# A change to a kernel

A Trainium2 kernel in Tile for eight cores. Each change is traced through the code before it is run; then its result is given, and at the end why.

## The reference

~~~python
import numpy as np
import jax
import jax.numpy as jnp
def _softmax(x, axis=-1):
    return jax.nn.softmax(x, axis=axis)
def _gelu(x):
    return jax.nn.gelu(x, approximate=True)
def _silu(x):
    return jax.nn.silu(x)
def _sigmoid(x):
    return jax.nn.sigmoid(x)
def _layernorm(x, axis=-1, eps=1e-05):
    m = jnp.mean(x, axis=axis, keepdims=True)
    v = jnp.var(x, axis=axis, keepdims=True)
    return (x - m) / jnp.sqrt(v + eps)
def _scatter_add(tgt, idx, src, axis=0):
    return tgt.at[idx].add(src)
def _segment_sum(src, seg, n):
    return jax.ops.segment_sum(src, seg, n)
kernel_name = 'mk_prb_d1_jaxref_r4_c44b06'
def setup_float32(seed: int=0):
    np.random.seed(seed)
    _w = jnp.asarray
    def _L0_attn_setup():
        import jax, jax.numpy as jnp
        import numpy as np
        B, T, D = (4, 512, 256)
        H, Dh = (16, 64)
        key = jax.random.key(0)
        ks = jax.random.split(key, 5)
        std_qkv = float(np.sqrt(2.0 / (Dh * D)))
        std_o = float(np.sqrt(2.0 / (D * Dh)))
        return {'x': jax.random.normal(ks[0], (B, T, D), dtype=jnp.float32), 'W_Q': jax.random.normal(ks[1], (H, Dh, D), dtype=jnp.float32) * std_qkv, 'b_Q': jnp.zeros((H, Dh), dtype=jnp.float32), 'W_K': jax.random.normal(ks[2], (H, Dh, D), dtype=jnp.float32) * std_qkv, 'b_K': jnp.zeros((H, Dh), dtype=jnp.float32), 'W_V': jax.random.normal(ks[3], (H, Dh, D), dtype=jnp.float32) * std_qkv, 'b_V': jnp.zeros((H, Dh), dtype=jnp.float32), 'W_O': jax.random.normal(ks[4], (H, D, Dh), dtype=jnp.float32) * std_o, 'b_O': jnp.zeros((D,), dtype=jnp.float32)}
    _L0_attn_in = _L0_attn_setup()
    def _L0_ffn_setup():
        import jax, jax.numpy as jnp
        import numpy as np
        E, K, H, I, SI = (32, 8, 256, 128, 512)
        CAP = 512
        LIMIT = 7.0
        SCALE = 2.5
        B, S = (2, 512)
        key = jax.random.key(0)
        ks = jax.random.split(key, 8)
        s = 0.02
        return {'hidden_states': jax.random.normal(ks[0], (B, S, H), jnp.float32), 'router_weight': jax.random.normal(ks[1], (E, H), jnp.float32) * s, 'e_score_correction_bias': jnp.zeros((E,), jnp.float32), 'gate_up_proj': jax.random.normal(ks[2], (E, 2 * I, H), jnp.float32) * s, 'down_proj': jax.random.normal(ks[3], (E, H, I), jnp.float32) * s, 'shared_gate': jax.random.normal(ks[4], (SI, H), jnp.float32) * s, 'shared_up': jax.random.normal(ks[5], (SI, H), jnp.float32) * s, 'shared_down': jax.random.normal(ks[6], (H, SI), jnp.float32) * s}
    _L0_ffn_in = _L0_ffn_setup()
    _d = {'L0_attn_x': _L0_attn_in['x'], 'L0_attn_W_Q': _L0_attn_in['W_Q'], 'L0_attn_b_Q': _L0_attn_in['b_Q'], 'L0_attn_W_K': _L0_attn_in['W_K'], 'L0_attn_b_K': _L0_attn_in['b_K'], 'L0_attn_W_V': _L0_attn_in['W_V'], 'L0_attn_b_V': _L0_attn_in['b_V'], 'L0_attn_W_O': _L0_attn_in['W_O'], 'L0_attn_b_O': _L0_attn_in['b_O'], 'L0_ffn_router_weight': _L0_ffn_in['router_weight'], 'L0_ffn_e_score_correction_bias': _L0_ffn_in['e_score_correction_bias'], 'L0_ffn_gate_up_proj': _L0_ffn_in['gate_up_proj'], 'L0_ffn_down_proj': _L0_ffn_in['down_proj'], 'L0_ffn_shared_gate': _L0_ffn_in['shared_gate'], 'L0_ffn_shared_up': _L0_ffn_in['shared_up'], 'L0_ffn_shared_down': _L0_ffn_in['shared_down']}
    _x0 = _d['L0_attn_x']
    _d['L0_attn_x'] = jax.random.normal(jax.random.fold_in(jax.random.key(0), 1), (2, 2048, 256), dtype=_x0.dtype)
    del _x0
    return _d
def reference_float32(L0_attn_x, L0_attn_W_Q, L0_attn_b_Q, L0_attn_W_K, L0_attn_b_K, L0_attn_W_V, L0_attn_b_V, L0_attn_W_O, L0_attn_b_O, L0_ffn_router_weight, L0_ffn_e_score_correction_bias, L0_ffn_gate_up_proj, L0_ffn_down_proj, L0_ffn_shared_gate, L0_ffn_shared_up, L0_ffn_shared_down):
    def _L0_attn_ref(x, W_Q, b_Q, W_K, b_K, W_V, b_V, W_O, b_O):
        import jax, jax.numpy as jnp
        import numpy as np
        B, T, D = (4, 512, 256)
        H, Dh = (16, 64)
        Q = jnp.einsum('btd,hkd->bthk', x, W_Q) + b_Q
        K = jnp.einsum('btd,hkd->bthk', x, W_K) + b_K
        V = jnp.einsum('btd,hkd->bthk', x, W_V) + b_V
        d_head = W_Q.shape[1]
        scores = jnp.einsum('bqhk,bshk->bhqs', Q, K) / jnp.sqrt(jnp.asarray(d_head, x.dtype))
        attn = jax.nn.softmax(scores, axis=-1)
        out_h = jnp.einsum('bhqs,bshk->bqhk', attn, V)
        return jnp.einsum('bqhk,hdk->bqd', out_h, W_O) + b_O
    def _L0_ffn_ref(hidden_states, router_weight, e_score_correction_bias, gate_up_proj, down_proj, shared_gate, shared_up, shared_down):
        import jax, jax.numpy as jnp
        import numpy as np
        E, K, H, I, SI = (32, 8, 256, 128, 512)
        CAP = 512
        LIMIT = 7.0
        SCALE = 2.5
        B, S = (2, 512)
        b, s, _ = hidden_states.shape
        T = b * s
        x = hidden_states.reshape(T, H)
        logits = x.astype(jnp.float32) @ router_weight.astype(jnp.float32).T
        scores = jax.nn.sigmoid(logits)
        _, idx = jax.lax.top_k(scores + e_score_correction_bias, K)
        w = jnp.take_along_axis(scores, idx, axis=1)
        w = w / (w.sum(-1, keepdims=True) + 1e-20) * SCALE
        e_flat = idx.reshape(-1)
        onehot = jax.nn.one_hot(e_flat, E, dtype=jnp.int32)
        pos = jnp.cumsum(onehot, axis=0) - onehot
        pos = jnp.take_along_axis(pos, e_flat[:, None], axis=1)[:, 0]
        keep = pos < CAP
        slot = jnp.where(keep, e_flat * CAP + pos, E * CAP)
        tok = jnp.arange(T * K) // K
        buf = jnp.zeros((E * CAP + 1, H), x.dtype).at[slot].set(x[tok])
        xe = buf[:E * CAP].reshape(E, CAP, H)
        gu = jnp.einsum('ech,eoh->eco', xe, gate_up_proj)
        g, u = (gu[..., :I], gu[..., I:])
        g = jnp.minimum(g, LIMIT)
        u = jnp.clip(u, -LIMIT, LIMIT)
        h = jax.nn.silu(g) * u
        ye = jnp.einsum('eci,ehi->ech', h, down_proj)
        yp = ye.reshape(E * CAP, H)[jnp.minimum(slot, E * CAP - 1)]
        yp = jnp.where(keep[:, None], yp, 0.0) * w.reshape(-1)[:, None]
        routed = jax.ops.segment_sum(yp, tok, num_segments=T).reshape(b, s, H)
        shared = jax.nn.silu(hidden_states @ shared_gate.T) * (hidden_states @ shared_up.T) @ shared_down.T
        return routed + shared
    x = L0_attn_x
    xn = _layernorm(x, axis=-1)
    x = x + _L0_attn_ref(xn, L0_attn_W_Q, L0_attn_b_Q, L0_attn_W_K, L0_attn_b_K, L0_attn_W_V, L0_attn_b_V, L0_attn_W_O, L0_attn_b_O) + _L0_ffn_ref(xn, L0_ffn_router_weight, L0_ffn_e_score_correction_bias, L0_ffn_gate_up_proj, L0_ffn_down_proj, L0_ffn_shared_gate, L0_ffn_shared_up, L0_ffn_shared_down)
    return x
_drawn_inputs = setup_float32
def setup_float32(seed=0):
    import zlib
    import numpy as np
    out = dict(_drawn_inputs(seed))
    spreads = {'L0_attn_b_Q': (0.0, 2.0),
     'L0_attn_b_K': (0.0, 2.0),
     'L0_attn_b_V': (0.0, 2.0),
     'L0_attn_b_O': (0.0, 1.339),
     'L0_ffn_e_score_correction_bias': (0.0, 0.8)}
    factors = {'L0_attn_W_Q': 42.611,
     'L0_attn_W_K': 34.998,
     'L0_attn_W_V': 36.1,
     'L0_ffn_router_weight': 8.0,
     'L0_ffn_gate_up_proj': 8.0,
     'L0_ffn_down_proj': 8.0,
     'L0_ffn_shared_gate': 8.0,
     'L0_ffn_shared_up': 8.0,
     'L0_ffn_shared_down': 8.0}
    for name, (base, spread) in spreads.items():
        noise = np.random.default_rng([zlib.crc32(name.encode()), seed]).standard_normal(out[name].shape)
        drawn = base * np.exp(spread * noise) if base else spread * noise
        out[name] = jnp.asarray(drawn.astype(out[name].dtype))
    for name, factor in factors.items():
        out[name] = (out[name] * factor).astype(out[name].dtype)
    return out
def setup_inputs():
    return {k: jnp.asarray(v).astype(jnp.bfloat16) for k, v in setup_float32(0).items()}
def reference(**inputs):
    out = reference_float32(**{k: v.astype(jnp.float32) for k, v in inputs.items()})
    return jax.tree.map(lambda v: v.astype(jnp.bfloat16), out)
~~~

## The kernel

This version passes the check below.

~~~python
import numpy as np
import ml_dtypes
import concourse.bass as bass
import concourse.tile as tile
from concourse import mybir
from concourse.kernels.custom_comms.mesh import (
    tile_mesh_allgather_device,
    tile_mesh_alltoall_device,
    tile_mesh_reducescatter_device,
)
BF = mybir.dt.bfloat16
F32 = mybir.dt.float32
I32 = mybir.dt.int32
ALU = mybir.AluOpType
ACTF = mybir.ActivationFunctionType
AX = mybir.AxisListType
GROUPS = [list(range(8))]
ROW = 288
ONES2 = float(np.array([0x3F803F80], np.uint32).view(np.float32)[0])
def input_shard_spec():
    heads = ("core_b", "hbm")
    every = ("core_a", "core_b", "hbm")
    return {
        "L0_attn_W_Q": (heads, None, None),
        "L0_attn_W_K": (heads, None, None),
        "L0_attn_W_V": (heads, None, None),
        "L0_attn_b_Q": (heads, None),
        "L0_attn_b_K": (heads, None),
        "L0_ffn_gate_up_proj": (every, None, None),
        "L0_ffn_down_proj": (every, None, None),
    }
def _consts():
    bf = ml_dtypes.bfloat16
    p = np.arange(128)
    ident = np.eye(128)
    same = (p[:, None] // 64) == (p[None, :] // 64)
    tri = (same & (p[:, None] <= p[None, :])).astype(np.float32)
    e = p // 32
    pre = ((e[:, None] == e[None, :]) & (p[:, None] < p[None, :])).astype(np.float32)
    alle = (e[:, None] == e[None, :]).astype(np.float32)
    cbf = np.stack([ident, tri, pre, alle], axis=1).astype(bf)
    j = (p % 32) // 8
    r = p % 8
    base = r * 8 + j * 2
    cf = np.zeros((128, 28), np.float32)
    cf[:, 0] = base
    cf[:, 1] = base + 1
    cf[:, 2] = 4096 + p
    cf[:, 4:20] = (np.arange(16)[None, :] % 4) * 128 + p[:, None]
    for k in range(4):
        cf[:, 20 + k] = e == k
        cf[:, 24 + k] = -1.0 * (e == k)
    return cbf, cf
def kernel(tc: tile.TileContext, ins: dict, outs: list) -> None:
    nc = tc.nc
    out = outs[0]
    x = ins["L0_attn_x"]
    cbf_np, cf_np = _consts()
    cbf_d = nc.inline_tensor(cbf_np, name="cbf_const")
    cf_d = nc.inline_tensor(cf_np, name="cf_const")
    tab_mine = nc.dram_tensor("tab_mine", [512, ROW], BF)
    tab_all = nc.dram_tensor("tab_all", [4096, ROW], BF)
    part_d = nc.dram_tensor("part_d", [4096 + 128, 256], BF)
    rout_d = nc.dram_tensor("rout_d", [512, 256], BF)
    from contextlib import ExitStack
    ctx = ExitStack()
    sb = ctx.enter_context(tc.sbuf_pool(name="sb", bufs=1))
    wk = ctx.enter_context(tc.sbuf_pool(name="wk", bufs=2))
    pp = ctx.enter_context(tc.psum_pool(name="pp", bufs=1))
    ET = mybir.EngineType
    def ps_s():
        return pp.tile([128, 512], F32, name="ps_s", tag="s", bufs=5)
    def ps_r(dt=F32, n=512):
        return pp.tile([128, n], dt, name="ps_r", tag="r", bufs=3)
    ps_st = ps_mi = ps_r
    with ctx, nc.allow_non_contiguous_dma(reason="small loads"), tc.manual_schedule(
        engines={ET.PE, ET.Activation, ET.DVE, ET.Pool, ET.SP}
    ):
        def load_T(eng, name, src, rows, cols):
            t = sb.tile([128, cols // 128, rows], BF, name=name)
            eng.dma_start_transpose(out=t[:], in_=src)
            return t
        pid = nc.sync.partition_id()
        xf = x.rearrange("b t d -> (b t) d")
        xt = []
        for c in range(4):
            t = sb.tile([128, 4, 256], BF, name=f"xt{c}")
            nc.sync.dma_start(
                out=t[:],
                in_=xf[bass.ds(pid // 4 * 2048 + c * 512, 512), :].rearrange("(t p) d -> p t d", p=128),
            )
            xt.append(t)
        wkT = load_T(nc.scalar, "wkT", ins["L0_attn_W_K"].rearrange("h k d -> (h k) d"), 256, 256)
        wqT = load_T(nc.scalar, "wqT", ins["L0_attn_W_Q"].rearrange("h k d -> (h k) d"), 256, 256)
        wvT = load_T(nc.scalar, "wvT", ins["L0_attn_W_V"].rearrange("h k d -> (h k) d"), 256, 256)
        cb = sb.tile([128, 4, 128], BF, name="cb")
        nc.gpsimd.dma_start(out=cb[:], in_=cbf_d[:, :, :])
        ident, tri, pre_m, alle = cb[:, 0, :], cb[:, 1, :], cb[:, 2, :], cb[:, 3, :]
        bqk = sb.tile([128, 4], BF, name="bqk")
        nc.gpsimd.dma_start(out=bqk[:, 2:4], in_=ins["L0_attn_b_K"].rearrange("(a h) k -> (h k) a", a=2))
        nc.gpsimd.dma_start(out=bqk[:, 0:2], in_=ins["L0_attn_b_Q"].rearrange("(a h) k -> (h k) a", a=2))
        pidg = nc.gpsimd.partition_id()
        xo = sb.tile([128, 4, 256], BF, name="xo")
        for b in range(2):
            nc.sync.dma_start(
                out=xo[b * 64:(b + 1) * 64, :, :],
                in_=x[b, :, :].rearrange("(j r p) d -> r p j d", r=8, p=64)[bass.ds(pid, 1), :, :, :].rearrange("r p j d -> (r p) j d"),
            )
        cf = sb.tile([128, 28], F32, name="cf")
        nc.sync.dma_start(out=cf[:], in_=cf_d[:, :])
        eb = sb.tile([128, 32], BF, name="eb")
        nc.sync.dma_start(out=eb[:], in_=ins["L0_ffn_e_score_correction_bias"][:].unsqueeze(0).broadcast_to([128, 32]))
        rwT = load_T(nc.sync, "rwT", ins["L0_ffn_router_weight"][:, :], 32, 256)
        wo_n = sb.tile([128, 2, 16, 64], BF, name="wo_n")
        for dt_ in range(2):
            nc.sync.dma_start(
                out=wo_n[:, dt_, :, :],
                in_=ins["L0_attn_W_O"][:, dt_ * 128:(dt_ + 1) * 128, :].rearrange("h d k -> d h k"),
            )
        sgT = load_T(nc.sync, "sgT", ins["L0_ffn_shared_gate"][:, :], 512, 256)
        suT = load_T(nc.sync, "suT", ins["L0_ffn_shared_up"][:, :], 512, 256)
        sdT = load_T(nc.sync, "sdT", ins["L0_ffn_shared_down"][:, :], 256, 512)
        guT = load_T(nc.sync, "guT", ins["L0_ffn_gate_up_proj"].rearrange("e o h -> (e o) h"), 1024, 256)
        dnT = load_T(nc.sync, "dnT", ins["L0_ffn_down_proj"].rearrange("e h i -> (e h) i"), 1024, 128)
        woT = sb.tile([128, 8, 256], BF, name="woT")
        for dt_ in range(2):
            nc.sync.dma_start_transpose(
                out=woT[:, :, dt_ * 128:(dt_ + 1) * 128],
                in_=wo_n[:, dt_, :, :].rearrange("p h k -> p (h k)"),
            )
        bv = sb.tile([128, 8], BF, name="bv")
        nc.sync.dma_start(out=bv[:], in_=ins["L0_attn_b_V"].rearrange("(a h) k -> (h k) a", a=8))
        bo = sb.tile([128, 256], BF, name="bo")
        nc.sync.dma_start(out=bo[:], in_=ins["L0_attn_b_O"][:].unsqueeze(0).broadcast_to([128, 256]))
        wz = sb.tile([128, 512], BF, name="wz")
        nc.gpsimd.memset(wz[:], 0.0)
        def warm_pe(n, w=512):
            for _ in range(n):
                for k in range(2):
                    ps = ps_s()
                    nc.tensor.matmul(out=ps[:, 0:w], lhsT=wz[:, 0:128], rhs=wz[:, 0:w], start=True, stop=True)
        warm_pe(10)
        QA = [sb.tile([128, 2048], BF, name=f"QA{h}") for h in range(4)]
        KA = [sb.tile([128, 2048], BF, name=f"KA{h}") for h in range(4)]
        V = sb.tile([128, 16, 4, 65], BF, name="V")
        for h in range(4):
            lo = (1 - h % 2) * 64
            nc.vector.memset(QA[h][lo:lo + 64, :].bitcast(F32), 0.0)
            nc.gpsimd.memset(KA[h][lo:lo + 64, :].bitcast(F32), ONES2)
        mcols = [sb.tile([128, 128], BF, name=f"mcol{k}") for k in range(6)]
        for t in mcols:
            nc.gpsimd.memset(t[:], 0.0)
        nc.gpsimd.memset(V[:, :, :, 64:65], 1.0)
        zt = sb.tile([128, 256], BF, name="zt")
        nc.gpsimd.memset(zt[:], 0.0)
        nc.sync.dma_start(
            out=part_d[:, :].rearrange("(n p) c -> p n c", p=128),
            in_=zt[:].unsqueeze(1).broadcast_to([128, 33, 256]),
        )
        iota5 = sb.tile([128, 512], F32, name="iota5")
        nc.gpsimd.iota(iota5[:], [[1, 512]], base=0, channel_multiplier=0, allow_small_or_imprecise_dtypes=True)
        warm = sb.tile([128, 1], F32, name="warm")
        nc.vector.memset(warm[:], 1.0)
        eps = sb.tile([128, 1], F32, name="eps")
        nc.vector.memset(eps[:], 1e-5)
        nc.scalar.activation(out=warm[:], in_=warm[:], func=ACTF.Sqrt)
        bqf = sb.tile([128, 4], F32, name="bqf")
        bq8 = sb.tile([128, 2], F32, name="bq8")
        nc.gpsimd.tensor_copy(out=bqf[:], in_=bqk[:])
        nc.gpsimd.tensor_scalar(out=bq8[:], in0=bqf[:, 0:2], scalar1=0.125, scalar2=None, op0=ALU.mult)
        def ln_stats(src, nm):
            st = wk.tile([128, 4, 6], F32, name=f"st_{nm}", tag="lnst")
            mv = sb.tile([128, 4, 2], F32, name=f"mv_{nm}")
            for i in range(4):
                nc.vector.bn_stats(out=st[:, i, :], in_=src[:, i, :])
            for i in range(4):
                nc.vector.bn_aggr(out=mv[:, i, :], in_=st[:, i, :])
            rs = sb.tile([128, 4], F32, name=f"rs_{nm}")
            nc.scalar.activation(out=rs[:], in_=mv[:, :, 1], func=ACTF.Sqrt, bias=eps[:, 0:1])
            return mv, rs
        xnT = [sb.tile([128, 2, 512], BF, name=f"xnT{c}") for c in range(4)]
        def ln_chunk(c, mv, rs):
            nc.vector.reciprocal(out=rs[:], in_=rs[:])
            xn = wk.tile([128, 4, 256], BF, name="xn")
            for i in (2, 0, 3, 1):
                (nc.gpsimd if i >= 2 else nc.vector).tensor_scalar(
                    out=xn[:, i, :], in0=xt[c][:, i, :], scalar1=mv[:, i, 0:1], scalar2=rs[:, i:i + 1],
                    op0=ALU.subtract, op1=ALU.mult,
                )
            pt = ps_st(BF, 1024)
            for dt_ in range(2):
                for i in range(4):
                    nc.tensor.transpose(
                        out=pt[:, dt_ * 512 + i * 128: dt_ * 512 + (i + 1) * 128],
                        in_=xn[:, i, dt_ * 128:(dt_ + 1) * 128], identity=ident,
                    )
            return pt
        def kq_mm(ps, wT, c, pr):
            for dt_ in range(2):
                nc.tensor.matmul(
                    out=ps, lhsT=wT[:, dt_, pr * 128:(pr + 1) * 128], rhs=xnT[c][:, dt_, :],
                    start=dt_ == 0, stop=dt_ == 1,
                )
        def k_evac(ps, c, pr):
            for par in range(2):
                rows = slice(par * 64, par * 64 + 64)
                nc.scalar.activation(
                    out=KA[2 * pr + par][rows, c * 512:(c + 1) * 512], in_=ps[rows], func=ACTF.Identity,
                    bias=bqf[rows, 2 + pr:3 + pr], scale=1.0,
                )
        def q_evac(ps, c, pr):
            for par in range(2):
                rows = slice(par * 64, par * 64 + 64)
                nc.scalar.activation(
                    out=QA[2 * pr + par][rows, c * 512:(c + 1) * 512], in_=ps[rows], func=ACTF.Identity,
                    bias=bq8[rows, pr:pr + 1], scale=0.125,
                )
        def k_pair(c, pr):
            ps = ps_mi()
            kq_mm(ps[:], wkT, c, pr)
            k_evac(ps[:], c, pr)
        def q_pair(c, pr):
            ps = ps_mi()
            kq_mm(ps[:], wqT, c, pr)
            q_evac(ps[:], c, pr)
        def v_half(c, hf, ps):
            for k in range(2):
                i = hf * 2 + k
                for dt_ in range(2):
                    nc.tensor.matmul(
                        out=ps[:, k * 256:(k + 1) * 256], lhsT=xnT[c][:, dt_, i * 128:(i + 1) * 128],
                        rhs=wvT[:, dt_, :], start=dt_ == 0, stop=dt_ == 1,
                    )
            nc.scalar.activation(
                out=V[:, c * 4 + hf * 2:c * 4 + hf * 2 + 2, :, 0:64],
                in_=ps.rearrange("p (t h k) -> p t h k", t=2, h=4), func=ACTF.Copy,
            )
        stages = [(c, pr) for c in range(4) for pr in range(2)]
        items = [(s, qt) for s in range(8) for qt in range(4)]
        NI = len(items)
        mxs = {}
        def unit(t, kc):
            s, qt = items[t]
            c, pr = stages[s]
            q0 = c * 512 + qt * 128
            if kc == 0:
                mxs[t] = wk.tile([128, 2, 4], F32, name="mx", bufs=6)
            ps = [ps_s(), ps_s()]
            for k in range(2):
                h = 2 * pr + (1 - k)
                rows = slice((1 - k) * 64, (1 - k) * 64 + 64)
                nc.tensor.matmul(
                    out=ps[k][:], lhsT=QA[h][rows, q0:q0 + 128], rhs=KA[h][rows, kc * 512:(kc + 1) * 512],
                    start=True, stop=True,
                )
            for k in range(2):
                nc.vector.tensor_reduce(out=mxs[t][:, k, kc:kc + 1], in_=ps[k][:], axis=AX.X, op=ALU.max)
        def fin_max(t):
            s, qt = items[t]
            c, pr = stages[s]
            q0 = c * 512 + qt * 128
            mc = mcols[t % 6]
            nc.vector.tensor_reduce(
                out=mc[:].rearrange("p (a b) -> p a b", a=2)[:, :, 0], in_=mxs[t][:], axis=AX.X, op=ALU.max, negate=True)
        def fin_pe(t):
            s, qt = items[t]
            c, pr = stages[s]
            q0 = c * 512 + qt * 128
            pt = ps_mi(BF, 128)
            nc.tensor.transpose(out=pt[:], in_=mcols[t % 6][:], identity=ident)
            nc.scalar.activation(out=QA[2 * pr][64:65, q0:q0 + 128], in_=pt[64:65, :], func=ACTF.Copy)
            nc.scalar.activation(out=QA[2 * pr + 1][0:1, q0:q0 + 128], in_=pt[0:1, :], func=ACTF.Copy)
        sts = {}
        avs = {}
        pts = {}
        Ons = {}
        def st_step(g):
            t, k = divmod(g, 8)
            s, qt = items[t]
            c, pr = stages[s]
            h = 2 * pr + k // 4
            q0 = c * 512 + qt * 128
            ps = ps_st()
            for m in range(4):
                kt = (k % 4) * 4 + m
                nc.tensor.matmul(
                    out=ps[:, m * 128:(m + 1) * 128], lhsT=KA[h][:, kt * 128:(kt + 1) * 128],
                    rhs=QA[h][:, q0:q0 + 128], start=True, stop=True,
                )
            pt = wk.tile([128, 512], BF, name="pt", bufs=12)
            nc.scalar.activation(out=pt[:], in_=ps[:], func=ACTF.Exp)
            pts[g] = pt
        def av_burst(j, steps=range(4)):
            t, par = divmod(j, 2)
            s, qt = items[t]
            c, pr = stages[s]
            h = 2 * pr + par
            if steps[0] == 0:
                avs[j] = ps_r(F32, 65)
            av = avs[j]
            for i in steps:
                pt = pts.pop(4 * j + i)
                for m in range(4):
                    kt = i * 4 + m
                    nc.tensor.matmul(
                        out=av[:], lhsT=pt[:, m * 128:(m + 1) * 128], rhs=V[:, kt, h, :],
                        start=kt == 0, stop=kt == 15,
                    )
            if steps[-1] == 3:
                av_fin(t, par, avs.pop(j))
        a2a_src = [sb.tile([128, 8, 64], BF, name=f"a2s{s}") for s in range(8)]
        a2a_dst = [sb.tile([128, 8, 64], BF, name=f"a2d{s}") for s in range(8)]
        avcs = {}
        def av_fin(t, par, av):
            s, qt = items[t]
            if par == 0:
                avcs[t] = wk.tile([128, 2, 65], F32, name="avc")
            avc = avcs[t]
            nc.scalar.activation(out=avc[:, par, :], in_=av[:], func=ACTF.Copy)
            if par == 0:
                return
            rl = wk.tile([128, 2], F32, name="rl")
            nc.vector.reciprocal(out=rl[:], in_=avc[:, :, 64])
            if qt == 0:
                Ons[s] = wk.tile([128, 4, 2, 64], BF, name="On")
            nc.gpsimd.tensor_tensor(
                out=Ons[s][:, qt, :, :], in0=avc[:, :, 0:64],
                in1=rl[:].unsqueeze(2).broadcast_to([128, 2, 64]), op=ALU.mult,
            )
        def a2a(s):
            pt = ps_mi(BF, 512)
            On = Ons.pop(s)
            for qt in range(4):
                nc.tensor.transpose(
                    out=pt[:, qt * 128:(qt + 1) * 128], in_=On[:, qt, :, :].rearrange("p a b -> p (a b)"), identity=ident)
            nc.scalar.activation(out=a2a_src[s][:].rearrange("p r t -> p (r t)"), in_=pt[:], func=ACTF.Copy)
            tile_mesh_alltoall_device(tc, a2a_dst[s][:], a2a_src[s][:], replica_groups=GROUPS)
        sh = {}
        xnf = wk.tile([128, 4, 256], F32, name="xnf", tag="ev")
        tab = sb.tile([128, 4, ROW], BF, name="tab")
        xlo = sb.tile([128, 4, 256], BF, name="xlo")
        xoT = sb.tile([128, 2, 512], BF, name="xoT")
        xlT = sb.tile([128, 2, 512], BF, name="xlT")
        mr = sb.tile([128, 8, 16], BF, name="mr")
        pre = sb.tile([128, 4, 256], F32, name="pre")
        def own_ln():
            mv, rs = stat
            nc.vector.reciprocal(out=rs[:], in_=rs[:])
            for i in range(4):
                nc.gpsimd.tensor_scalar(
                    out=xnf[:, i, :], in0=xo[:, i, :], scalar1=mv[:, i, 0:1], scalar2=rs[:, i:i + 1],
                    op0=ALU.subtract, op1=ALU.mult,
                )
            nc.gpsimd.tensor_copy(out=tab[:, :, 0:256], in_=xnf[:])
            nc.gpsimd.tensor_tensor(out=xlo[:], in0=xnf[:], in1=tab[:, :, 0:256], op=ALU.subtract)
        def own_T(src, dst):
            pt = ps_mi(BF, 1024)
            for dt_ in range(2):
                for i in range(4):
                    nc.tensor.transpose(
                        out=pt[:, dt_ * 512 + i * 128: dt_ * 512 + (i + 1) * 128],
                        in_=src[:, i, dt_ * 128:(dt_ + 1) * 128], identity=ident,
                    )
            nc.scalar.activation(out=dst[:].rearrange("p a t -> p (a t)"), in_=pt[:], func=ACTF.Copy)
        def router():
            plg = ps_mi(F32, 128)
            for i in range(4):
                n = 0
                for src in (xoT, xlT):
                    for dt_ in range(2):
                        nc.tensor.matmul(
                            out=plg[:, i * 32:(i + 1) * 32], lhsT=src[:, dt_, i * 128:(i + 1) * 128],
                            rhs=rwT[:, dt_, :], start=n == 0, stop=n == 3,
                        )
                        n += 1
            sc = sb.tile([128, 4, 32], F32, name="sc")
            nc.scalar.activation(out=sc[:].rearrange("p a b -> p (a b)"), in_=plg[:], func=ACTF.Tanh, scale=0.5)
            nc.gpsimd.tensor_scalar(out=sc[:], in0=sc[:], scalar1=0.5, scalar2=0.5, op0=ALU.mult, op1=ALU.add)
            scb = sb.tile([128, 4, 32], F32, name="scb")
            nc.gpsimd.tensor_tensor(out=scb[:], in0=sc[:], in1=eb[:].unsqueeze(1).broadcast_to([128, 4, 32]), op=ALU.add)
            mx8 = sb.tile([128, 4, 8], F32, name="mx8")
            for i in range(4):
                nc.vector.max(out=mx8[:, i, :], in_=scb[:, i, :])
            msk = sb.tile([128, 4, 32], F32, name="msk")
            for i in range(4):
                nc.gpsimd.tensor_scalar(out=msk[:, i, :], in0=scb[:, i, :], scalar1=mx8[:, i, 7:8], scalar2=None, op0=ALU.is_ge)
            mk = sb.tile([128, 8, 4, 4], BF, name="mk")
            nc.gpsimd.tensor_copy(out=mk[:], in_=msk[:].rearrange("p j (s e) -> p s j e", s=8))
            wt = sb.tile([128, 4, 32], F32, name="wt")
            nc.gpsimd.tensor_tensor(out=wt[:], in0=sc[:], in1=msk[:], op=ALU.mult)
            sh["wt"] = wt
            tile_mesh_alltoall_device(tc, mr[:], mk[:].rearrange("p s j e -> p s (j e)"), replica_groups=GROUPS)
        def router2():
            wt = sh.pop("wt")
            wsum = sb.tile([128, 4], F32, name="wsum")
            nc.vector.tensor_reduce(out=wsum[:], in_=wt[:], axis=AX.X, op=ALU.add)
            nc.vector.tensor_scalar(out=wsum[:], in0=wsum[:], scalar1=1e-20, scalar2=0.4, op0=ALU.add, op1=ALU.mult)
            nc.vector.reciprocal(out=wsum[:], in_=wsum[:])
            nc.gpsimd.tensor_tensor(out=tab[:, :, 256:288], in0=wt[:], in1=wsum[:].unsqueeze(2).broadcast_to([128, 4, 32]), op=ALU.mult)
            nc.sync.dma_start(out=tab_mine[:, :].rearrange("(j p) f -> p j f", p=128), in_=tab[:])
            tile_mesh_allgather_device(tc, tab_all[:, :], tab_mine[:, :], replica_groups=GROUPS)
        hs = sb.tile([128, 4, 512], BF, name="hs")
        xb = sb.tile([128, 4, 256], F32, name="xb")
        def sh_bias():
            bvb = sb.tile([128, 8, 128], BF, name="bvb")
            nc.gpsimd.tensor_copy(out=bvb[:], in_=bv[:].unsqueeze(2).broadcast_to([128, 8, 128]))
            sh["bvb"] = bvb
        def sh_bias2():
            bias_o = sb.tile([128, 256], F32, name="bias_o")
            bvb = sh.pop("bvb")
            ps = ps_mi(F32, 256)
            for k in range(8):
                nc.tensor.matmul(out=ps[:], lhsT=bvb[:, k, :], rhs=woT[:, k, :], start=k == 0, stop=k == 7)
            nc.vector.tensor_tensor(out=bias_o[:], in0=ps[:], in1=bo[:], op=ALU.add)
            nc.gpsimd.tensor_tensor(out=xb[:], in0=xo[:], in1=bias_o[:].unsqueeze(1).broadcast_to([128, 4, 256]), op=ALU.add)
        def sh_gate(si):
            pg = ps_mi()
            for dt_ in range(2):
                nc.tensor.matmul(out=pg[:], lhsT=sgT[:, dt_, si * 128:(si + 1) * 128], rhs=xoT[:, dt_, :], start=dt_ == 0, stop=dt_ == 1)
            th = wk.tile([128, 512], BF, name="th2")
            nc.scalar.activation(out=th[:], in_=pg[:], func=ACTF.Tanh, scale=0.5)
            a = wk.tile([128, 512], BF, name="sa", tag="eg2")
            nc.scalar.activation(out=a[:], in_=pg[:], func=ACTF.Copy, scale=0.5)
            nc.gpsimd.tensor_tensor(out=th[:], in0=th[:], in1=a[:], op=ALU.mult)
            nc.gpsimd.tensor_tensor(out=a[:], in0=th[:], in1=a[:], op=ALU.add)
            sh[si] = a
        def sh_up(si):
            pu = ps_mi()
            for dt_ in range(2):
                nc.tensor.matmul(out=pu[:], lhsT=suT[:, dt_, si * 128:(si + 1) * 128], rhs=xoT[:, dt_, :], start=dt_ == 0, stop=dt_ == 1)
            u = wk.tile([128, 512], BF, name="eu")
            nc.scalar.activation(out=u[:], in_=pu[:], func=ACTF.Copy)
            nc.gpsimd.tensor_tensor(out=hs[:, si, :], in0=sh.pop(si)[:], in1=u[:], op=ALU.mult)
        def sh_down(i2):
            py = ps_mi()
            for k in range(2):
                i = i2 * 2 + k
                for si in range(4):
                    nc.tensor.matmul(out=py[:, k * 256:(k + 1) * 256], lhsT=hs[:, si, i * 128:(i + 1) * 128], rhs=sdT[:, si, :], start=si == 0, stop=si == 3)
            nc.vector.tensor_tensor(
                out=pre[:, i2 * 2:i2 * 2 + 2, :].rearrange("p a b -> p (a b)"), in0=py[:],
                in1=xb[:, i2 * 2:i2 * 2 + 2, :].rearrange("p a b -> p (a b)"), op=ALU.add)
        idx_g = sb.tile([128, 16], I32, name="idx_g")
        idx_s = sb.tile([128, 16], I32, name="idx_s")
        ext = sb.tile([128, 2, 68], BF, name="ext")
        cnt = sb.tile([128, 2], BF, name="cnt")
        lsb = sb.tile([128, 128], BF, name="lsb")
        ge = sb.tile([128, 2, 2, 512], BF, name="ge")
        exm = sb.tile([128, 2, 4, 2, 68], BF, name="exm")
        r16 = sb.tile([128, 16, 68], F32, name="r16")
        def pos1():
            mperm = sb.tile([128, 4, 4, 8], BF, name="mperm")
            nc.vector.tensor_copy(out=mperm[:], in_=mr[:].rearrange("p r (j e) -> p e j r", e=4))
            pl = ps_mi(F32, 128)
            nc.tensor.matmul(out=pl[:], lhsT=tri, rhs=mperm[:].rearrange("p e j r -> p (e j r)"), start=True, stop=True)
            nc.vector.tensor_copy(out=lsb[:], in_=pl[:])
        def pos2():
            plt = ps_mi(BF, 128)
            nc.tensor.transpose(out=plt[:], in_=lsb[:], identity=ident)
            nc.vector.tensor_copy(out=ext[:, :, 0:64], in_=plt[:].rearrange("p (b t) -> p b t", b=2))
            nc.vector.tensor_copy(out=cnt[:], in_=ext[:, :, 63])
        def pos3():
            pT = ps_mi(F32, 4)
            nc.tensor.matmul(out=pT[:, 0:2], lhsT=pre_m, rhs=cnt[:], start=True, stop=True)
            nc.tensor.matmul(out=pT[:, 2:3], lhsT=alle, rhs=cnt[:, 0:1], start=True, stop=True)
            ts = sb.tile([128, 4], F32, name="ts")
            nc.vector.tensor_copy(out=ts[:, 0:3], in_=pT[:, 0:3])
            nc.vector.tensor_tensor(out=ts[:, 1:2], in0=ts[:, 1:2], in1=ts[:, 2:3], op=ALU.add)
            te = sb.tile([128, 2], F32, name="te")
            nc.vector.tensor_tensor(out=te[:], in0=ts[:, 0:2], in1=cnt[:], op=ALU.add)
            tse = sb.tile([128, 2, 2], F32, name="tse")
            nc.vector.tensor_scalar(out=tse[:, 0, :], in0=ts[:, 0:2], scalar1=512.0, scalar2=None, op0=ALU.min)
            nc.vector.tensor_scalar(out=tse[:, 1, :], in0=te[:], scalar1=512.0, scalar2=None, op0=ALU.min)
            nc.vector.tensor_copy(out=ext[:, :, 64], in_=tse[:, 0, :])
            nc.vector.tensor_tensor(out=ext[:, :, 65], in0=tse[:, 0, :], in1=ext[:, :, 64], op=ALU.subtract)
            nc.vector.tensor_copy(out=ext[:, :, 66], in_=cf[:, 0:2])
            nc.vector.memset(ext[:, :, 67:68], 1.0)
            for a in range(2):
                for b in range(2):
                    nc.gpsimd.tensor_scalar(out=ge[:, a, b, :], in0=iota5[:], scalar1=tse[:, a, b:b + 1], scalar2=None, op0=ALU.is_ge)
        def pos4():
            for a in range(2):
                nc.gpsimd.tensor_tensor(
                    out=exm[:, a, :, :, :].rearrange("p e b f -> p e (b f)"),
                    in0=ext[:].rearrange("p b f -> p (b f)").unsqueeze(1).broadcast_to([128, 4, 136]),
                    in1=cf[:, 20 + 4 * a:24 + 4 * a].unsqueeze(2).broadcast_to([128, 4, 136]), op=ALU.mult)
        def pos5(e):
            pr = ps_mi(F32, 272)
            for k in range(4):
                n = 0
                for a in range(2):
                    for b in range(2):
                        nc.tensor.matmul(
                            out=pr[:, k * 68:(k + 1) * 68], lhsT=ge[:, a, b, k * 128:(k + 1) * 128], rhs=exm[:, a, e, b, :],
                            start=n == 0, stop=n == 3,
                        )
                        n += 1
            nc.scalar.activation(out=r16[:, e * 4:(e + 1) * 4, :].rearrange("p a b -> p (a b)"), in_=pr[:], func=ACTF.Copy)
        def pos6():
            cl = sb.tile([128, 16], F32, name="cl")
            nc.vector.tensor_tensor(out=cl[:], in0=cf[:, 4:20], in1=r16[:, :, 64], op=ALU.subtract)
            nc.vector.tensor_tensor(out=cl[:], in0=cl[:], in1=r16[:, :, 65], op=ALU.subtract)
            cmp = sb.tile([128, 16, 64], BF, name="cmp")
            nc.vector.tensor_tensor(out=cmp[:], in0=r16[:, :, 0:64], in1=cl[:].unsqueeze(2).broadcast_to([128, 16, 64]), op=ALU.is_le)
            tok = sb.tile([128, 16], F32, name="tok")
            nc.vector.tensor_reduce(out=tok[:], in_=cmp[:], axis=AX.X, op=ALU.add)
            nc.vector.scalar_tensor_tensor(out=tok[:], in0=r16[:, :, 66], scalar=64.0, in1=tok[:], op0=ALU.mult, op1=ALU.add)
            nc.vector.tensor_tensor(out=tok[:], in0=tok[:], in1=r16[:, :, 67], op=ALU.mult)
            nc.vector.tensor_copy(out=idx_g[:], in_=tok[:])
            inv = sb.tile([128, 16], F32, name="inv")
            nc.vector.tensor_scalar(out=inv[:], in0=r16[:, :, 67], scalar1=-1.0, scalar2=1.0, op0=ALU.mult, op1=ALU.add)
            nc.vector.scalar_tensor_tensor(out=tok[:], in0=inv[:], scalar=cf[:, 2:3], in1=tok[:], op0=ALU.mult, op1=ALU.add)
            nc.vector.tensor_copy(out=idx_s[:], in_=tok[:])
        xes, wss, egs, eus = {}, {}, {}, {}
        def ex_gather(e):
            xe = wk.tile([128, 4, ROW], BF, name="xe")
            for k in range(4):
                ct = e * 4 + k
                nc.gpsimd.indirect_dma_start(
                    out=xe[:, k, :], out_offset=None, in_=tab_all[:, :],
                    in_offset=bass.IndirectOffsetOnAxis(ap=idx_g[:, ct:ct + 1].bitcast(mybir.dt.uint32), axis=0),
                )
            xes[e] = xe
        def ex_T(e):
            xe = xes[e]
            ws = wk.tile([128, 4], F32, name="ws")
            nc.gpsimd.tensor_scalar(
                out=ws[:].unsqueeze(2), in0=xe[:, :, bass.ds(256 + pidg * 4 + e, 1)], scalar1=0.5, scalar2=None, op0=ALU.mult,
            )
            wss[e] = ws
            xeT = wk.tile([128, 2, 512], BF, name="xeT")
            pt = ps_mi(BF, 1024)
            for dt_ in range(2):
                for k in range(4):
                    nc.tensor.transpose(
                        out=pt[:, dt_ * 512 + k * 128: dt_ * 512 + (k + 1) * 128],
                        in_=xe[:, k, dt_ * 128:(dt_ + 1) * 128], identity=ident,
                    )
            nc.vector.tensor_copy(out=xeT[:].rearrange("p a t -> p (a t)"), in_=pt[:])
            xes[e] = xeT
        def ex_gate(e):
            xeT = xes[e]
            pg = ps_mi()
            for dt_ in range(2):
                nc.tensor.matmul(out=pg[:], lhsT=guT[:, dt_, e * 256:e * 256 + 128], rhs=xeT[:, dt_, :], start=dt_ == 0, stop=dt_ == 1)
            g = wk.tile([128, 512], BF, name="eg2")
            nc.vector.tensor_scalar(out=g[:], in0=pg[:], scalar1=7.0, scalar2=None, op0=ALU.min)
            th = wk.tile([128, 512], BF, name="th2")
            nc.scalar.activation(out=th[:], in_=g[:], func=ACTF.Tanh, scale=0.5)
            egs[e] = (g, th)
        def ex_up(e):
            xeT = xes.pop(e)
            pu = ps_mi()
            for dt_ in range(2):
                nc.tensor.matmul(out=pu[:], lhsT=guT[:, dt_, e * 256 + 128:e * 256 + 256], rhs=xeT[:, dt_, :], start=dt_ == 0, stop=dt_ == 1)
            u = wk.tile([128, 512], BF, name="eu")
            nc.vector.tensor_scalar(out=u[:], in0=pu[:], scalar1=7.0, scalar2=-7.0, op0=ALU.min, op1=ALU.max)
            g, th = egs.pop(e)
            nc.gpsimd.tensor_tensor(out=th[:], in0=th[:], in1=g[:], op=ALU.mult)
            nc.gpsimd.tensor_tensor(out=g[:], in0=th[:], in1=g[:], op=ALU.add)
            hh = wk.tile([128, 512], BF, name="hh")
            nc.gpsimd.tensor_tensor(out=hh[:], in0=g[:], in1=u[:], op=ALU.mult)
            eus[e] = hh
        def ex_down(e, k2):
            hh = eus[e]
            py = ps_mi()
            for k in range(2):
                kk = k2 * 2 + k
                nc.tensor.matmul(out=py[:, k * 256:(k + 1) * 256], lhsT=hh[:, kk * 128:(kk + 1) * 128], rhs=dnT[:, 0, e * 256:(e + 1) * 256], start=True, stop=True)
            for k in range(2):
                kk = k2 * 2 + k
                yw = wk.tile([128, 256], BF, name="yw", bufs=6)
                nc.scalar.activation(out=yw[:], in_=py[:, k * 256:(k + 1) * 256], func=ACTF.Copy, scale=wss[e][:, kk:kk + 1])
                ct = e * 4 + kk
                nc.gpsimd.indirect_dma_start(
                    out=part_d[:, :], out_offset=bass.IndirectOffsetOnAxis(ap=idx_s[:, ct:ct + 1].bitcast(mybir.dt.uint32), axis=0),
                    in_=yw[:], in_offset=None, compute_op=ALU.add,
                )
        rt = sb.tile([128, 4, 256], BF, name="rt")
        def routed_rs():
            tile_mesh_reducescatter_device(
                tc, rout_d[:, :], part_d[0:4096, :], "R (S n) c -> S n c", replica_groups=GROUPS,
            )
            nc.sync.dma_start(out=rt[:], in_=rout_d[:, :].rearrange("(j p) c -> p j c", p=128))
        def routed_add():
            nc.gpsimd.tensor_tensor(out=pre[:], in0=pre[:], in1=rt[:], op=ALU.add)
        def out_part(s):
            c, pr = stages[s]
            ps = ps_mi(F32, 256)
            for n in range(4):
                for b in range(2):
                    nc.tensor.matmul(
                        out=ps[b * 64:(b + 1) * 64, :], lhsT=a2a_dst[s][:, b * 4 + n, :],
                        rhs=woT[:, n * 2 + pr, :], start=n == 0, stop=n == 3,
                    )
            if pr == 0:
                nc.vector.tensor_tensor(out=pre[:, c, :], in0=ps[:], in1=pre[:, c, :], op=ALU.add)
                return
            fin = wk.tile([128, 256], BF, name="fin")
            nc.vector.tensor_tensor(out=fin[:], in0=ps[:], in1=pre[:, c, :], op=ALU.add)
            ev = wk.tile([128, 8, 256], BF, name="ev")
            tile_mesh_allgather_device(tc, ev[:], fin[:], "R p f -> S p R f", replica_groups=GROUPS)
            for b in range(2):
                (nc.sync if b else nc.scalar if c == 3 else nc.sync).dma_start(
                    out=out[b, c * 512:(c + 1) * 512, :].rearrange("(r p) d -> p r d", p=64),
                    in_=ev[b * 64:(b + 1) * 64, :, :],
                )
        bg = {"a": [], "d": [], "n": []}
        def at(kind, j, f, *args):
            bg[kind].append((j, len(bg[kind]), lambda: f(*args)))
        for c in range(4):
            for hf in range(2):
                at("a", c // 2, lambda c=c, hf=hf: v_half(c, hf, ps_r()[:]))
        at("a", 2, q_pair, 0, 1)
        at("a", 2, k_pair, 0, 1)
        at("a", 3, k_pair, 1, 1)
        at("a", 3, k_pair, 2, 1)
        at("a", 4, k_pair, 3, 1)
        at("n", 2, own_ln)
        at("a", 5, own_T, tab, xoT)
        at("a", 6, own_T, xlo, xlT)
        at("a", 7, router)
        at("n", 8, router2)
        at("a", 8, q_pair, 1, 0)
        at("a", 9, q_pair, 1, 1)
        at("n", 9, sh_bias)
        at("d", 11, pos1)
        at("d", 13, pos2)
        at("d", 15, pos3)
        at("n", 16, pos4)
        for e in range(4):
            at("a", 18 + e, pos5, e)
        at("n", 23, pos6)
        at("n", 23, ex_gather, 0)
        at("n", 24, ex_gather, 1)
        at("d", 17, sh_bias2)
        at("a", 10, q_pair, 2, 0)
        at("a", 11, q_pair, 2, 1)
        for si in range(4):
            at("a", (12, 15, 23, 26)[si], sh_gate, si)
            at("a", (13, 16, 24, 28)[si], sh_up, si)
        at("a", 34, sh_down, 0)
        at("a", 39, sh_down, 1)
        at("a", 36, q_pair, 3, 0)
        at("a", 37, q_pair, 3, 1)
        for e in range(4):
            j0 = 25 + 6 * e
            at("d", j0, ex_T, e)
            at("d", j0 + 2, ex_gate, e)
            if e + 2 < 4:
                at("n", j0 + 1, ex_gather, e + 2)
            at("d", j0 + 4, ex_up, e)
            at("a", j0 + 7, ex_down, e, 0)
            at("a", j0 + 8, ex_down, e, 1)
        for s in range(7):
            at("a", 8 * (s + 1) + 3, a2a, s)
        at("d", 49, out_part, 0)
        at("d", 51, out_part, 2)
        at("d", 53, out_part, 4)
        at("n", 53, routed_rs)
        at("n", 60, routed_add)
        at("a", 61, out_part, 1)
        at("a", 61, out_part, 3)
        at("a", 62, out_part, 5)
        at("d", 63, out_part, 6)
        for k in bg:
            bg[k].sort()
        def xT_copy(c, pt):
            nc.vector.tensor_copy(out=xnT[c][:].rearrange("p a t -> p (a t)"), in_=pt[:])
        def kq(which, c, pr):
            ps = ps_r()
            kq_mm(ps[:], wkT if which == "k" else wqT, c, pr)
            (k_evac if which == "k" else q_evac)(ps[:], c, pr)
        st0 = ln_stats(xt[0], "c0")
        st1 = ln_stats(xt[1], "c1")
        T0 = ln_chunk(0, *st0)
        warm_pe(2)
        st2 = ln_stats(xt[2], "c2")
        xT_copy(0, T0)
        kq("k", 0, 0)
        kq("q", 0, 0)
        T1 = ln_chunk(1, *st1)
        warm_pe(2)
        st3 = ln_stats(xt[3], "c3")
        xT_copy(1, T1)
        kq("k", 1, 0)
        warm_pe(2)
        T2 = ln_chunk(2, *st2)
        xT_copy(2, T2)
        kq("k", 2, 0)
        warm_pe(2)
        T3 = ln_chunk(3, *st3)
        stat = ln_stats(xo, "o")
        xT_copy(3, T3)
        kq("k", 3, 0)
        units = [(t, kc) for t in range(NI) for kc in range(4)]
        un = 0
        def emit_units(n):
            nonlocal un
            while un < min(n, len(units)):
                unit(*units[un])
                t_ = units[un][0]
                un += 1
                if sum(1 for u in units[:un] if u[0] == t_) == 4:
                    fin_max(t_)
        nc.scalar.activation(out=warm[:], in_=warm[:], func=ACTF.Exp)
        emit_units(8)
        def slot(kind, j):
            q = bg[kind]
            if q and q[0][0] <= j:
                q.pop(0)[2]()
                while q and (j < 5 or j > 59 or kind == "n") and q[0][0] <= j:
                    q.pop(0)[2]()
        def st2(g):
            for q in (g, g + 1):
                if q < NI * 8:
                    st_step(q)
        fin_pe(0)
        NJ = NI * 2
        jd = 0
        for j in range(NJ):
            t, half = divmod(j, 2)
            last = j == NJ - 1
            st2(4 * j)
            if half == 0:
                if t + 1 < NI:
                    fin_pe(t + 1)
            else:
                slot("d", j)
            emit_units(10 + 2 * (j + 1) if j > 4 else 8 + 2 * (j + 1))
            st2(4 * j + 2)
            slot("n", j)
            slot("a", j)
            while jd < j - (2 if j < 2 else 0):
                av_burst(jd)
                jd += 1
        av_burst(NJ - 1)
        assert un == len(units), un
        for k in bg:
            while bg[k]:
                bg[k].pop(0)[2]()
        a2a(7)
        out_part(7)
~~~

## The check

Each version is built for the chip and then run in the instruction-level simulator with its race detector on. The run must end, and the outputs must be finite and agree with the reference within bounds. A version can fail by a data race, a semaphore race, a deadlock, NaN or inf, wrong values, a read of memory that it has not written, or a refusal by the build. The simulator fills memory that was never written with NaN and refuses most reads of bytes that still belong to an earlier tile. Tile gives a tile its slot at its first write; tiles of one tag take their slots in the order in which the code first writes them, while other ready work may be reordered; a deadlock over slots is found when the kernel is built.

## Change 1, to the kernel above

~~~diff
--- before.py
+++ after.py
@@ -556,10 +556,9 @@
             u = wk.tile([128, 512], BF, name="eu")
             nc.vector.tensor_scalar(out=u[:], in0=pu[:], scalar1=7.0, scalar2=-7.0, op0=ALU.min, op1=ALU.max)
             g, th = egs.pop(e)
-            nc.gpsimd.tensor_tensor(out=th[:], in0=th[:], in1=g[:], op=ALU.mult)
-            nc.gpsimd.tensor_tensor(out=g[:], in0=th[:], in1=g[:], op=ALU.add)
+            nc.vector.tensor_tensor(out=u[:], in0=u[:], in1=g[:], op=ALU.mult)
             hh = wk.tile([128, 512], BF, name="hh")
-            nc.gpsimd.tensor_tensor(out=hh[:], in0=g[:], in1=u[:], op=ALU.mult)
+            nc.vector.scalar_tensor_tensor(out=hh[:], in0=th[:], scalar=1.0, in1=u[:], op0=ALU.add, op1=ALU.mult)
             eus[e] = hh
         def ex_down(e, k2):
             hh = eus[e]
@@ -608,9 +607,8 @@
         bg = {"a": [], "d": [], "n": []}
         def at(kind, j, f, *args):
             bg[kind].append((j, len(bg[kind]), lambda: f(*args)))
-        for c in range(4):
-            for hf in range(2):
-                at("a", c // 2, lambda c=c, hf=hf: v_half(c, hf, ps_r()[:]))
+        for c, hf in ((2, 1), (3, 0), (3, 1)):
+            at("a", 0, lambda c=c, hf=hf: v_half(c, hf, ps_r()[:]))
         at("a", 2, q_pair, 0, 1)
         at("a", 2, k_pair, 0, 1)
         at("a", 3, k_pair, 1, 1)
@@ -644,27 +642,37 @@
         at("a", 36, q_pair, 3, 0)
         at("a", 37, q_pair, 3, 1)
         for e in range(4):
-            j0 = 25 + 6 * e
+            j0 = 25 + 5 * e
             at("d", j0, ex_T, e)
-            at("d", j0 + 2, ex_gate, e)
+            at("d", j0 + 1, ex_gate, e)
             if e + 2 < 4:
                 at("n", j0 + 1, ex_gather, e + 2)
-            at("d", j0 + 4, ex_up, e)
-            at("a", j0 + 7, ex_down, e, 0)
-            at("a", j0 + 8, ex_down, e, 1)
+            at("d", j0 + 2, ex_up, e)
+            at("a", j0 + 5, ex_down, e, 0)
+            at("a", j0 + 6, ex_down, e, 1)
         for s in range(7):
             at("a", 8 * (s + 1) + 3, a2a, s)
-        at("d", 49, out_part, 0)
-        at("d", 51, out_part, 2)
-        at("d", 53, out_part, 4)
-        at("n", 53, routed_rs)
-        at("n", 60, routed_add)
-        at("a", 61, out_part, 1)
-        at("a", 61, out_part, 3)
-        at("a", 62, out_part, 5)
+        at("d", 48, out_part, 0)
+        at("d", 50, out_part, 2)
+        at("d", 52, out_part, 4)
+        at("n", 49, routed_rs)
+        at("n", 56, routed_add)
+        at("a", 58, out_part, 1)
+        at("a", 60, out_part, 3)
+        at("a", 61, out_part, 5)
         at("d", 63, out_part, 6)
         for k in bg:
             bg[k].sort()
+        units = [(t, kc) for t in range(NI) for kc in range(4)]
+        un = 0
+        def emit_units(n):
+            nonlocal un
+            while un < min(n, len(units)):
+                unit(*units[un])
+                t_ = units[un][0]
+                un += 1
+                if sum(1 for u in units[:un] if u[0] == t_) == 4:
+                    fin_max(t_)
         def xT_copy(c, pt):
             nc.vector.tensor_copy(out=xnT[c][:].rearrange("p a t -> p (a t)"), in_=pt[:])
         def kq(which, c, pr):
@@ -680,31 +688,29 @@
         kq("k", 0, 0)
         kq("q", 0, 0)
         T1 = ln_chunk(1, *st1)
-        warm_pe(2)
         st3 = ln_stats(xt[3], "c3")
         xT_copy(1, T1)
         kq("k", 1, 0)
-        warm_pe(2)
         T2 = ln_chunk(2, *st2)
+        v_half(0, 0, ps_r()[:])
         xT_copy(2, T2)
         kq("k", 2, 0)
-        warm_pe(2)
         T3 = ln_chunk(3, *st3)
-        stat = ln_stats(xo, "o")
+        emit_units(1)
         xT_copy(3, T3)
         kq("k", 3, 0)
-        units = [(t, kc) for t in range(NI) for kc in range(4)]
-        un = 0
-        def emit_units(n):
-            nonlocal un
-            while un < min(n, len(units)):
-                unit(*units[un])
-                t_ = units[un][0]
-                un += 1
-                if sum(1 for u in units[:un] if u[0] == t_) == 4:
-                    fin_max(t_)
+        emit_units(2)
+        stat = ln_stats(xo, "o")
         nc.scalar.activation(out=warm[:], in_=warm[:], func=ACTF.Exp)
-        emit_units(8)
+        v_half(0, 1, ps_r()[:])
+        emit_units(3)
+        v_half(1, 0, ps_r()[:])
+        emit_units(4)
+        v_half(1, 1, ps_r()[:])
+        emit_units(5)
+        v_half(2, 0, ps_r()[:])
+        emit_units(6)
+        fin_pe(0)
         def slot(kind, j):
             q = bg[kind]
             if q and q[0][0] <= j:
@@ -715,7 +721,6 @@
             for q in (g, g + 1):
                 if q < NI * 8:
                     st_step(q)
-        fin_pe(0)
         NJ = NI * 2
         jd = 0
         for j in range(NJ):
@@ -725,8 +730,7 @@
             if half == 0:
                 if t + 1 < NI:
                     fin_pe(t + 1)
-            else:
-                slot("d", j)
+            slot("d", j)
             emit_units(10 + 2 * (j + 1) if j > 4 else 8 + 2 * (j + 1))
             st2(4 * j + 2)
             slot("n", j)
~~~

### Trace

1. The hunks, in order.
   - `ex_up`: two Pool ops and the Pool product become a DVE `tensor_tensor` in place on `u` (tag "eu") and a DVE `scalar_tensor_tensor` into `hh`.
   - The background `v_half` list shrinks to (2,1), (3,0), (3,1), all at "a" 0.
   - The expert stride drops from 6 to 5, with closer `ex_gate`, `ex_up` and `ex_down` slots (tags eg2, th2, eu, hh, ws, xe, xeT, yw).
   - The `out_part` slots, `routed_rs` and `routed_add` move (`pre`, `rt`, `part_d`, tag "ev").
   - `emit_units` is defined earlier.
   - In the prologue several `warm_pe(2)` calls go, five `v_half` calls come in (PSUM tag "r"), `stat` moves, `emit_units(8)` becomes single steps up to `emit_units(6)`, and `fin_pe(0)` moves up.
   - `slot("d", j)` now runs at every j.

2. `ex_up` arithmetic. Before: th·g, then + g, then · u, which is g·u·(1+th). Now: `u = u*g`, then `(th + 1.0) * u`, the same product. The factor 0.5 still comes from `ws`. All operands are bf16 in SBUF starting at partition 0, so no DVE instruction has two SBUF inputs in different quadrants, the hang the Trainium skill describes under VectorE. `u` is written by DVE one instruction earlier, and Tile adds the semaphore. Closed.

3. The "a" queue, popped one per j between 5 and 59. Ties go by order of appending.
   - 11 q_pair(2,1), 12 a2a(0), 13 and 14 gate and up 0, 15 and 16 gate and up 1.
   - 18 pos5(0), 19 pos5(1), 20 a2a(1), 21 pos5(2), 22 pos5(3), 23 gate 2, 24 up 2, 26 gate 3, 27 a2a(2), 28 up 3.
   - 30 and 31 ex_down(0,·), 34 sh_down(0), 35 ex_down(1,0), 36 a2a(3), 37 q_pair(3,0), 38 ex_down(1,1), 39 q_pair(3,1), 40 sh_down(1).
   - 41 and 42 ex_down(2,·), 43 a2a(4), 45 and 46 ex_down(3,·), 51 a2a(5), 58 out_part(1), 59 a2a(6), 60 out_part(3), 61 out_part(5).

   Does pos6 at "n" 23 come after pos5(3)? Yes, that is at 22.

4. Expert tags with two slots. `xe` for e=2 is written at n 26, after `ex_T(0)` at d 25; e=3 at n 31, after `ex_T(1)` at d 30. `ws` for e=3 at d 40 needs ex_down(1,1), at a 38. `hh` for e=3 at d 42 needs the same one. For eg2, the order gate 2 (a 23), ex_gate(0) (d 26), gate 3 (a 26), ex_gate(1) (d 31), ex_gate(2) (d 36) finds its readers at up 2 (24), ex_up(0) (27) and up 3 (28). th2 and eu follow the same order. No slot waits on a later reader.

5. Tail. Does `routed_rs` at n 49 read `part_d` after the last scatter-add? That is emitted at a 46, and Tile tracks the DRAM tensor. `sh_down(1)` fills the second half of `pre` at 40, before the out_parts at d 48, 50 and 52. `routed_add` at n 56 precedes out_part(1) at 58, the first one to form `fin`. a2a(6) at 59 precedes out_part(6) at d 63. Closed.

6. V. Chunks (0,0) to (2,0) are issued in the prologue after their `xT_copy`. The other three run at j = 0, since `slot` loops for j < 5. `av_burst(0)` first runs at j = 2. The "r" slots rotate T1=0, k10=1, T2=2, v00=0, k20=1, T3=2, k30=0, and each earlier consumer is already emitted. Closed.

7. Early units. `emit_units(1)` issues (t=0, kc=0), reading KA chunk 0. `emit_units(2)` issues kc=1. By `emit_units(4)` KA chunk 3 has been written by `kq("k", 3, 0)`, and `fin_max(0)` follows unit 3. `fin_pe(0)` after `emit_units(6)` therefore reads a filled `mcols[0]`. `stat` is assigned before `own_ln` at n 2.

8. `fin_pe(t+1)` in the main loop. The prologue now ends with un = 6: units (0,0..3), (1,0), (1,1). At j = 0 the loop runs `st2(0)`, then `if half == 0: if t + 1 < NI: fin_pe(t + 1)`, that is `fin_pe(1)`, and only then `emit_units(10)`. Does `fin_max(1)` precede `fin_pe(1)`? It is emitted when four units of t=1 are out, which means un = 8. Formerly `emit_units(8)` gave exactly that. With un = 6, units (1,2) and (1,3) and `fin_max(1)` come out in `emit_units(10)`, after `fin_pe(1)`.

9. What `fin_pe(1)` then reads. `mcols[1]` has been set by `nc.gpsimd.memset(t[:], 0.0)`, so the read is of written memory. Its transpose gives zeros in rows 0 and 64. These go to `QA[0][64:65, 128:256]` and `QA[1][0:1, 128:256]`. `fin_max(1)` later writes the true values into `mcols[1]`, but Tile sees only a write after a read and orders it behind. No later `fin_pe(1)` exists, and the next use of that tile is t = 7, which rewrites it first.

10. Other trips. At j = 2, `fin_pe(2)` needs un = 12, and j = 1 emitted 8 + 4 = 12. At j = 6, `fin_pe(4)` needs 20, and j = 5 emitted 22. At j = 60, `fin_pe(31)` needs 128, and `10 + 2*60 = 130` is capped at 128. Only item 1 loses its maximum.

11. Effect on item 1. Its scores in `st_step` for g = 8..15 are KAᵀQA with the added ones-row term equal to 0, so `Exp` runs on the unshifted score. Size: W_Q standard deviation is sqrt(2/16384) × 42.6 ≈ 0.47, so Q is about 0.47 × 16 ≈ 7.5, with bias about 7.8. K is 0.387 × 16 ≈ 6.2, with bias about 6.5. The score deviation is about sqrt(64) × 7.8 × 6.5 / 8 ≈ 51. Over 2048 keys the maximum is commonly above 150, while fp32 exp overflows near 88.7.

12. So `pt` holds inf in many columns. The `av` matmul sums inf times V of either sign, and the ones column yields inf. `avc` carries inf or NaN, `rl` becomes 0, and inf × 0 in the Pool product is NaN. It enters `On` for queries 128 to 255 of both heads, then a2a(0) and the output.

13. Weighing. The expert, tail and V moves all close, and every lost order is one that Tile cannot restore, because `fin_pe(1)` legally reads the memset zeros. The missing maximum for item 1 follows from emission order alone, so it holds on every schedule. It is not a race, since Tile orders the accesses, nor a read of unwritten bytes. The scale of the scores turns it into overflow rather than a small error. The forecast is inf in the exponentials and then NaN.

Verdict before the run: it produces NaN or inf (chance of passing: 3 in 100).

### Result

The version produced NaN or inf.

~~~text
concourse.bass_interp.WorkerFailure: Worker process crashed during simulation: 1 (exit code 1), 2 (exit code 1), 3 (exit code 1), 4 (exit code 1), 5 (exit code 1), 6 (exit code 1), 7 (exit code 1), 8 (exit code 1)
Worker 1 raised bass_rust.NonfiniteError: dt.float32@ps_r_629_set:[[512, 128], [1, 512]]_acted has 2769 nonfinite elements, 4.22515869140625%
(The other workers' errors are in this exception's `raised`, and on stderr.)
~~~

## Trying a fix

Steps 8 to 12 found it: `fin_pe(1)` precedes `fin_max(1)`. The message's 2769 nonfinite values among 65536 are `Exp` results over one [128, 512] fp32 `ps_r` tile. Step 11's deviation of 51 puts about 4.1% above 88.7, against 4.225% printed.

~~~diff
--- before.py
+++ after.py
@@ -712,4 +712,5 @@
         emit_units(6)
         fin_pe(0)
+        emit_units(8)
         def slot(kind, j):
             q = bg[kind]
~~~

Units (1,2), (1,3) and `fin_max(1)` now precede the loop, so `fin_pe(1)` transposes real maxima. Later trips keep their counts: 12 before `fin_pe(2)`, 16 before `fin_pe(3)`. The four products in flight still rotate through the five "s" slots, and DVE reads them in order. The main risk is a second fault in the moved expert or tail slots, hidden because the run stopped early; their readers recount in order. Chance of passing: 88 in 100.

The patched version passed the check.

The pass confirms that issuing units (1,2) and (1,3) and `fin_max(1)` before the loop removes the nonfinite values; the patched version was not run on a chip. It cures the fault by restoring the missing order. It gives up only the delay of those two units to j = 0, where two units remain instead of four. Moving `fin_pe(1)` behind j = 0's `emit_units(10)` is another place. That the message's tile belongs to item 1 is likely, not printed.

## Why change 1 failed

Tile orders accesses as they are emitted, so a read emitted before its producer legally gets the old bytes. Before the change, `emit_units(8)` ahead of the loop put all four units of item 1 and `fin_max(1)` in front of `fin_pe(1)`.

On a chip the same emission order leaves the maximum out, so the printed code shows real harm, not only an objection of the checker (not run).

The trace in hindsight. The forecast was right. Step 8 decided it by setting un = 6 against `fin_pe(1)` ahead of `emit_units(10)`; step 11 made the missing maximum an overflow rather than a small error. Recounted: Q about 7.8, K about 6.5, scores about 51, and un of 12, 22 and 128 in step 10 all hold, as do the queue slots of step 3 and the "r" rotation of step 6. Step 12's path from inf to NaN in `On` was not reached, because the message stops at an activation result. The patched version's pass also bears out the expert, tail and V orders of steps 4 to 6, which the first run did not show.

To carry over. When a change moves producer steps or their consumers in a software-pipelined loop or its prologue, recount the emitted steps at the consumer of each item, because a buffer that already holds written bytes, from a memset or an earlier item, lets an early read pass as an ordinary one.
